# Placement of the first two u-row broadcast loads in the GpSimd queue's first-layer store loop

A Trainium2 kernel in raw Bass, reviewed for correctness before it was run.

## The reference

~~~python
import numpy as np
import jax
import jax.numpy as jnp
def _softmax(x, axis=-1):
    return jax.nn.softmax(x, axis=axis)
def _gelu(x):
    return jax.nn.gelu(x, approximate=True)
def _silu(x):
    return jax.nn.silu(x)
def _sigmoid(x):
    return jax.nn.sigmoid(x)
def _layernorm(x, axis=-1, eps=1e-5):
    m = jnp.mean(x, axis=axis, keepdims=True)
    v = jnp.var(x, axis=axis, keepdims=True)
    return (x - m) / jnp.sqrt(v + eps)
def _scatter_add(tgt, idx, src, axis=0):
    return tgt.at[idx].add(src)
def _segment_sum(src, seg, n):
    return jax.ops.segment_sum(src, seg, n)
kernel_name = 'mk_adj_preln_d2_adj_64_ec429f'
def setup_inputs(seed: int = 0):
    np.random.seed(seed)
    _w = jnp.asarray
    def _rec_inputs():
        import jax
        import jax.numpy as jnp
        _gk = jax.random.key(seed)
        x = -0.001547 + 1.001 * jax.random.normal(jax.random.fold_in(_gk, 1), (8192, 64), jnp.float32)
        _a = jax.random.bernoulli(jax.random.fold_in(_gk, 2), 0.000976562, (8192, 8192))
        _a = jnp.logical_or(_a, jnp.swapaxes(_a, -1, -2))
        _a = jnp.logical_or(_a, jnp.eye(8192, dtype=bool))
        adj = _a.astype(jnp.int32)
        return x, adj
    x, adj = _rec_inputs()
    def _L0_gnn_setup():
        import jax, jax.numpy as jnp
        import numpy as np
        N = 4096
        C = 64
        GDEP = 2
        HID = 32
        ALPHA = 0.2
        NEG_INF = jnp.float32(-9000000000000000.0)
        def _gat_layer(h, adj_mask, W_l, lw, lb, a):
            Wh = h @ W_l
            L1, L2 = (lw[:C], lw[C:])
            u = Wh @ L1 @ a
            v = Wh @ L2 @ a
            c = lb @ a
            e = jax.nn.leaky_relu(u + v.T + c, negative_slope=ALPHA)
            scores = jnp.where(adj_mask, e, NEG_INF)
            att = jax.nn.softmax(scores, axis=1)
            return jax.nn.elu(att @ Wh)
        key = jax.random.key(seed)
        ks = jax.random.split(key, 8)
        x = jax.random.normal(ks[0], (N, C), jnp.float32)
        adj = jax.random.randint(ks[1], (N, N), 0, 2, jnp.int32)
        W = jax.random.normal(ks[2], (GDEP, C, C), jnp.float32) / np.sqrt(C)
        lin_w = jax.random.normal(ks[3], (GDEP, 2 * C, HID), jnp.float32) / np.sqrt(2 * C)
        lin_b = jnp.zeros((GDEP, HID), jnp.float32)
        attn = jax.random.normal(ks[4], (GDEP, HID, 1), jnp.float32) / np.sqrt(HID)
        mlp_w = jax.random.normal(ks[5], ((GDEP + 1) * C, C), jnp.float32) / np.sqrt((GDEP + 1) * C)
        mlp_b = jnp.zeros((C,), jnp.float32)
        return dict(x=x, adj=adj, W=W, lin_w=lin_w, lin_b=lin_b, attn=attn, mlp_w=mlp_w, mlp_b=mlp_b)
    _L0_gnn_all = _L0_gnn_setup()
    _L0_gnn_in = {k: v for k, v in _L0_gnn_all.items() if k in ('W', 'lin_w', 'lin_b', 'attn', 'mlp_w', 'mlp_b', )}
    del _L0_gnn_all
    def _L1_gnn_setup():
        import jax, jax.numpy as jnp
        import numpy as np
        N = 20000
        F = 64
        O = 64
        key = jax.random.key(seed)
        k1, k2, k3 = jax.random.split(key, 3)
        x = jax.random.normal(k1, (N, F), dtype=jnp.float32)
        adj = jax.random.randint(k2, (N, N), 0, 2, dtype=jnp.int32)
        stdv = float(np.sqrt(6.0 / (2 * F + O)))
        weight = jax.random.uniform(k3, (2 * F, O), dtype=jnp.float32, minval=-stdv, maxval=stdv)
        bias = jnp.zeros((O,), dtype=jnp.float32)
        return {'x': x, 'adj': adj, 'weight': weight, 'bias': bias}
    _L1_gnn_all = _L1_gnn_setup()
    _L1_gnn_in = {k: v for k, v in _L1_gnn_all.items() if k in ('weight', 'bias', )}
    del _L1_gnn_all
    return {
        "x": x,
        "adj": adj,
        "L0_gnn_W": _L0_gnn_in["W"],
        "L0_gnn_lin_w": _L0_gnn_in["lin_w"],
        "L0_gnn_lin_b": _L0_gnn_in["lin_b"],
        "L0_gnn_attn": _L0_gnn_in["attn"],
        "L0_gnn_mlp_w": _L0_gnn_in["mlp_w"],
        "L0_gnn_mlp_b": _L0_gnn_in["mlp_b"],
        "L1_gnn_weight": _L1_gnn_in["weight"],
        "L1_gnn_bias": _L1_gnn_in["bias"],
    }
def reference(x, adj, L0_gnn_W, L0_gnn_lin_w, L0_gnn_lin_b, L0_gnn_attn, L0_gnn_mlp_w, L0_gnn_mlp_b, L1_gnn_weight, L1_gnn_bias):
    import jax
    import jax.numpy as jnp
    def _L0_gnn_ref(x, adj, W, lin_w, lin_b, attn, mlp_w, mlp_b):
        import jax, jax.numpy as jnp
        import numpy as np
        N = 4096
        C = 64
        GDEP = 2
        HID = 32
        ALPHA = 0.2
        NEG_INF = jnp.float32(-9000000000000000.0)
        def _gat_layer(h, adj_mask, W_l, lw, lb, a):
            Wh = h @ W_l
            L1, L2 = (lw[:C], lw[C:])
            u = Wh @ L1 @ a
            v = Wh @ L2 @ a
            c = lb @ a
            e = jax.nn.leaky_relu(u + v.T + c, negative_slope=ALPHA)
            scores = jnp.where(adj_mask, e, NEG_INF)
            att = jax.nn.softmax(scores, axis=1)
            return jax.nn.elu(att @ Wh)
        mask = adj > 0
        h = x
        outs = [h]
        for i in range(GDEP):
            h = ALPHA * x + (1.0 - ALPHA) * _gat_layer(h, mask, W[i], lin_w[i], lin_b[i], attn[i])
            outs.append(h)
        ho = jnp.concatenate(outs, axis=-1)
        return ho @ mlp_w + mlp_b
    def _L1_gnn_ref(x, adj, weight, bias):
        import jax, jax.numpy as jnp
        import numpy as np
        N = 20000
        F = 64
        O = 64
        a = (adj == 1).astype(x.dtype)
        deg = jnp.sum(a, axis=1, keepdims=True)
        x1 = a @ x / deg
        n_x = jnp.concatenate([x1, x], axis=1)
        return n_x @ weight + bias
    h = jnp.maximum(_layernorm(x, axis=-1), 0.0)
    x = x + _L0_gnn_ref(h, adj, L0_gnn_W, L0_gnn_lin_w, L0_gnn_lin_b, L0_gnn_attn, L0_gnn_mlp_w, L0_gnn_mlp_b)
    h = jnp.maximum(_layernorm(x, axis=-1), 0.0)
    x = x + _L1_gnn_ref(h, adj, L1_gnn_weight, L1_gnn_bias)
    return x
_drawn_inputs = setup_inputs
def setup_inputs(seed=0):
    import zlib
    import numpy as np
    out = dict(_drawn_inputs(seed))
    spreads = {'L0_gnn_lin_b': (0.0, 0.8), 'L0_gnn_mlp_b': (0.0, 0.1), 'L1_gnn_bias': (0.0, 0.1)}
    factors = {'L0_gnn_lin_w': 3.44, 'L0_gnn_attn': 3.469}
    for name, (base, spread) in spreads.items():
        noise = np.random.default_rng([zlib.crc32(name.encode()), seed]).standard_normal(out[name].shape)
        drawn = base * np.exp(spread * noise) if base else spread * noise
        out[name] = jnp.asarray(drawn.astype(out[name].dtype))
    for name, factor in factors.items():
        out[name] = (out[name] * factor).astype(out[name].dtype)
    return out
~~~

## The kernel before

This version passed the check below.

Parts that the change does not touch are left out, as marked.

~~~python
import concourse.bass as bass
from concourse import mybir
from contextlib import ExitStack
FP32 = mybir.dt.float32
BF16 = mybir.dt.bfloat16
FP16 = mybir.dt.float16
FP8 = mybir.dt.float8e3
U16 = mybir.dt.uint16
I32 = mybir.dt.int32
U32 = mybir.dt.uint32
U8 = mybir.dt.uint8
ALU = mybir.AluOpType
ACT = mybir.ActivationFunctionType
AX = mybir.AxisListType
RMAX = bass.bass_isa.ReduceOp.max
P = 128
N = 8192
C = 64
CE = C + 1
HID = 32
T = N // P
ALPHA = 0.2
EPS = 1e-5
SHIFT = 60.0
CHJ = 1024
NCH = N // CHJ
QC = CHJ // 256
TC = CHJ // P
RG = 1024
IT = RG // P
NG = N // RG
NT = NG * NCH
PB = CHJ * RG // (4 * P)
LU = QC * NT
WC = 3 * CE
WF = 2 * CE
WO = WC
WR = WC + WF + 1
MC = 2 * C + 1
HC = 2 * C + 2
NW = 3 * HC + C
BITS = (0x01, 0x04, 0x10, 0x40)
BITV = (2.0 ** -6, 2.0 ** -4, 2.0 ** -2, 2.0)
TOP = 16384.0 * BITV[0]
BIG = 2.0 ** 40
WTOP = 512.0
YTOP = 4.0
HTOP = 4096.0
ROOT = 0x5F3759DF
SPLIT_ON, SPLIT_OFF, SPLIT_Y = 5, 3, 3
NA, NP, NS, NO = 3, 4, 8, 6
KB = 1024
# ... lines 53 to 68 left out
def gnn_program(nc, x, adj, w, lin_w, lin_b, attn, mlp_w, mlp_b, w1, bias1, out):
    ctx = ExitStack()
    with ctx:
        def sb(name, shape, dt):
            return ctx.enter_context(nc.sbuf_tensor(name, shape, dt))
        def sem(name):
            return ctx.enter_context(nc.semaphore(name))
        codes_d = nc.dram_tensor("codes_d", (NT, P, PB), U8).ap()
        u_d = nc.dram_tensor("u_d", (2, N), FP32).ap()
        h0_d = nc.dram_tensor("h0_d", (P, T * C), FP32).ap()
        m0_d = nc.dram_tensor("m0_d", (P, T * C), FP32).ap()
        m1_d = nc.dram_tensor("m1_d", (P, T * C), FP32).ap()
        base_d = nc.dram_tensor("base_d", (P, T * C), FP32).ap()
# ... lines 82 to 98 left out
        fac = sb("fac", [P, T], FP32)
        sm = sb("sm", [P, 3 * T], FP32)
        meanw = sb("meanw", [P, CE], FP32)
        ymul = sb("ymul", [P, T], FP32)
        hsum = sb("hsum", [P, 16], FP32)
        hs = sb("hs", [P, 1], FP32)
        pmx = sb("pmx", [P, 2, NG], FP32)
        hmx = sb("hmx", [P, 2, 2], FP32)
        hsc = sb("hsc", [P, 4], FP32)
        hq = sb("hq", [P, 2, 2], FP32)
        cv = sb("cv", [P, 1], FP32)
        nonb = sb("nonb", [P, IT], FP32)
        rd = sb("rd", [P, IT], FP32)
        ln = sb("ln", [P, 6, IT], FP32)
        wcat = sb("wcat", [P, 4 * HC], FP32)
        w16 = sb("w16", [P, 2, 4 * HC], FP16)
        wmx = sb("wmx", [P, 2, 2], FP32)
        mxr = sb("mxr", [2, 1], FP32)
        diag = sb("diag", [2, 2], FP32)
        ones2 = sb("ones2", [2, P], FP32)
        identf = sb("identf", [P, P], FP32)
        wsc = sb("wsc", [P, 8], FP32)
        identb = sb("identb", [P, P], BF16)
        identh = sb("identh", [P, P], FP16)
        la = sb("la", [C, 2, 2], FP32)
        cb = sb("cb", [P, 2], FP32)
        mlpb = sb("mlpb", [P, C], FP32)
        b1b = sb("b1b", [P, C], FP32)
        region = sb("region", [P, 94 * KB], U8)
        bank = [ctx.enter_context(nc.psum_tensor(f"bank{i}", [P, 512], FP32)) for i in range(8)]
        def at(off, n, dt):
            return region[:, off:off + n].bitcast(dt)
        adjb = [at(16 * i * KB, 16 * KB, I32).rearrange("p (t j) -> p t j", j=CHJ) for i in range(NA)]
        code = at(48 * KB, 8 * KB, U8).rearrange("p (t j) -> p t j", j=CHJ)
        packed = at(56 * KB, 2 * KB, U8)
        pt = [at(58 * KB + 2 * i * KB, 2 * KB, U8) for i in range(NP)]
        onb = [at(66 * KB + 2 * i * KB, 2 * KB, U8) for i in range(NS)]
        offb = [at(82 * KB + 2 * i * KB, 2 * KB, U8) for i in range(NO)]
        xq = [at(78 * KB + 4 * ((k + 1) % 4) * KB, 4 * KB, FP32).rearrange("p (t c) -> p t c", c=C) for k in range(4)]
        m0 = [at(78 * KB + 2 * ((k + 2) % 8) * KB, 2 * KB, FP32).rearrange("p (t c) -> p t c", c=C) for k in range(NG)]
        xi = [at(2 * i * KB, 2 * KB, FP32).rearrange("p (t c) -> p t c", c=C) for i in range(2)]
        xb = [packed, at(4 * KB, 2 * KB, U8)]
        part5 = parts[:, :].rearrange("p (t j c) -> p t j c", j=5, c=CE)
        rsum = parts[:, 0:IT * 2 * CE].rearrange("p (t s c) -> p t s c", s=2, c=CE)
        spare = [parts[:, IT * 2 * CE + i * IT * C:IT * 2 * CE + (i + 1) * IT * C].rearrange("p (t c) -> p t c", c=C) for i in range(3)]
        cen, x2b = spare[0], spare[1:3]
        lin = parts[0:C, 0:128].rearrange("p (l k h) -> p l k h", l=2, k=2)
        linp = parts[0:C, 128:256].rearrange("p (l k h) -> p l k h", l=2, k=2)
        wtd = parts[0:C, 256:512].rearrange("p (l c) -> p l c", l=2)
        atb = parts[:, 512:576].rearrange("p (l h) -> p l h", l=2)
        lbb = parts[:, 576:640].rearrange("p (l h) -> p l h", l=2)
        lbp = parts[:, 640:704].rearrange("p (l h) -> p l h", l=2)
        scratch = wsplit[:, :, :].rearrange("p t c -> p (t c)")
        hn = scratch[:, 0:2 * T * C].bitcast(FP32).rearrange("p (t c) -> p t c", c=C)
        hcat0 = scratch[:, 2 * T * C:4 * T * C].bitcast(FP16).rearrange("p (t c) -> p t c", c=2 * C)
        ln0 = sm[:, :].rearrange("p (s t) -> p s t", t=T)
        hsb = att[:, 0:2, :].rearrange("p t c -> p (t c)")
        ee = po[:, :, 0:C]
        sq = ee
        yb = ub[0][:, 0:IT * C].rearrange("p (t c) -> p t c", c=C)
        fin = [hb[0][:, :, :], hb[1][:, :, :]]
        xg = [stg[i][:, :, 2:] for i in range(2)]
        woff = wsplit[:, :, :].bitcast(FP16)
        wf16 = wsplit[:, :, :].rearrange("p t c -> p (t c)")[:, 0:T * MC].bitcast(FP16).rearrange("p (t c) -> p t c", c=MC)
        acc_on = [bank[it // 2][:, (it % 2) * WC:(it % 2 + 1) * WC] for it in range(IT)]
        acc_off = [bank[4 + it // 3][:, (it % 3) * WF:(it % 3 + 1) * WF] for it in range(IT)]
        acc_m = [[bank[3 * h + it // 3][:, (it % 3) * MC:(it % 3 + 1) * MC] for it in range(IT)] for h in range(2)]
        tpb = bank[7]
        winv, ysc, yinv = wsc[:, 5:6], wsc[:, 6:7], wsc[:, 7:8]
        x_v = x.rearrange("(k q p b) c -> k p q (b c)", k=4, p=P, b=2)
        xin_v = x.rearrange("(g q p b) c -> g p q (b c)", g=NG, p=P, b=2)
        out_v = out.rearrange("(g q p b) c -> g p q (b c)", g=NG, p=P, b=2)
        adj_v = adj.rearrange("(g h t p) j -> g h p t j", h=2, t=4, p=P)
        u_v = u_d.rearrange("l (g q p b) -> l g p q b", g=NG, p=P, b=2)
        def grp(k):
            return slice(IT * k, IT * k + IT)
        def quarter(k):
            return slice(16 * k, 16 * k + 16)
        def dgrp(d, k):
            return d.rearrange("p (t c) -> p t c", c=C)[:, grp(k), :]
        def pairs(ap):
            return ap.rearrange("p (q b) c -> p q (b c)", b=2)
        def wide(v, n=C):
            return v.unsqueeze(2).to_broadcast([P, IT, n])
        def wide16(v):
            return v.unsqueeze(2).to_broadcast([P, 16, C])
        MORDER = [(0, c) for c in range(6)] + [(1, c) for c in range(6)] + [(0, 6), (0, 7), (1, 6), (1, 7)] + \
                 [(g, c) for g in range(2, NG) for c in range(NCH)]
        x_in = [sem(f"x_loaded{k}") for k in range(4)]
        wts_a, wts, const = sem("attention_weights_loaded"), sem("weights_loaded"), sem("constants_made")
        wch, la_s, wt_p, wt_s, wa_p = sem("weight_chain"), sem("lin_attn_made"), sem("w_transposed"), sem("wt_copied"), sem("w_attn_product")
        wx_r, wqs, w_ready = sem("weight_max_parts"), sem("weight_scale_chain"), sem("weights_split")
        mx_t, mx_d, mx_b = sem("max_transposed"), sem("max_diagonal"), sem("max_spread")
        s_cen, s_sq, hn_r, hi0_r, cat0_r, h0_st = (sem("centred"), sem("squares"), sem("h0_ready"), sem("h0_high"), sem("h0_split"),
                                                   sem("h0_stored"))
        h_r, hi_r, cat_r = sem("h_ready"), sem("h_high"), sem("h_split")
        m0_st, m_st = [sem(f"m0_stored{k}") for k in range(NG)], [sem(f"m1_stored{i}") for i in range(2)]
        tT, hT_r, mm_done, mm_out, mm_v, d_r = (sem("h_transposed"), sem("ht_ready"), sem("products"), sem("products_taken"),
                                                sem("products_taken_by_vector"), sem("v_u_ready"))
        u_r, bv_r, w_first = sem("u_ready"), sem("v_scaled"), sem("first_tiles_split")
        u_st = [sem(f"u_stored{i}") for i in range(2)]
        ub_in = [sem(f"u_loaded{i}") for i in range(2)]
        vm, ea, eb, bch, scl = sem("max_parts"), sem("exp_args"), sem("exps"), sem("scale_chain"), sem("scaled")
        w_on, w_off, sch, w_y = sem("on_side_split"), sem("off_side_split"), sem("split_chain"), sem("y_split")
        sp_a, sp_h, sp_b, sp_m = sem("split_scaled"), sem("split_high"), sem("split_rest"), sem("split_middle")
        hs_r, mw_p, mw_r = sem("h_sum"), sem("mean_product"), sem("mean_ready")
        sgn, on_r, off_r, on_done, off_done = sem("ramps"), sem("on_ready"), sem("off_ready"), sem("on_used"), sem("off_used")
        on_sum, off_sum = sem("on_sums_done"), sem("off_sums_done")
        on_out = [sem(f"on_sums_taken{l}") for l in range(2)]
        off_out = [sem(f"off_sums_taken{l}") for l in range(2)]
        adj_in = [sem(f"adj_loaded{i}") for i in range(NA)]
        c_st = [sem(f"codes_stored{i}") for i in range(NP)]
        coded, pairs_r, packed_r, tp_done, p_in = sem("coded"), sem("pairs_packed"), sem("packed"), sem("codes_transposed"), sem("codes_taken")
        c_in = [sem(f"codes_loaded{i}") for i in range(NP)]
        red, ech, mn_r, ex_r = sem("sums_added"), sem("row_chain"), sem("exp_arg"), sem("exp_done")
        clip = sem("exp_arg_clipped")
        hg_in = [sem(f"h0_loaded{i}") for i in range(2)]
        xg_in = [sem(f"m0_m1_loaded{i}") for i in range(2)]
        xi_in = [sem(f"x_again_loaded{i}") for i in range(2)]
        g_cat, g_tT, g_hT, g_mm, g_x2, xm_r = sem("h2_split"), sem("h2_transposed"), sem("h2t_ready"), sem("h2_product"), sem("x2_ready"), sem("x_m0_m1_added")
        q_cat, q_tT, q_hT, q_mm, q_out = sem("h3_split"), sem("h3_transposed"), sem("h3t_ready"), sem("h3_products"), sem("h3_products_taken")
        lch, base_r = sem("norm_chain"), sem("base_ready")
        base_st = [sem(f"base_stored{i}") for i in range(2)]
        mixed, eq, used, summed, taken, mch = sem("mixed"), sem("equal_one"), sem("eq_used"), sem("mean_sums_done"), sem("mean_sums_taken"), sem("mean_chain")
        bs_in = [sem(f"base_loaded{i}") for i in range(2)]
        o_r, o_st = sem("out_ready"), [sem(f"out_stored{i}") for i in range(2)]
        NWA, NWT = 16 * 6, 16 * 8
        def nth(l, c):
            return c if l == 0 else NCH - 2 + c
        def columns(buf, it, b):
            return buf.bitcast(FP8).rearrange("k (h p r b) -> k h r b p", h=IT // 2, r=2, b=2)[:, it // 2, it % 2, b, :]
        with nc.Block() as block:
            @block.sync
            def _(sp):
                for k in range(4):
                    sp.dma_start(pairs(xq[k]), x_v[k]).then_inc(x_in[k], 16)
                for hf in range(2):
                    sp.dma_start(wcat[C * hf:C * (hf + 1), 0:2 * HC].rearrange("c (l x) -> c l x", x=HC)[:, :, 0:C],
                                 w.rearrange("l c o -> c l o")).then_inc(wts_a, 16)
                for k in range(2):
                    sp.dma_start(lin[:, :, k, :], lin_w[:, C * (1 - k):C * (2 - k), :].rearrange("l c h -> c l h")).then_inc(wts_a, 16)
                sp.dma_start(atb, attn.rearrange("l h o -> l (h o)").partition_broadcast(P)).then_inc(wts_a, 16)
                sp.dma_start(lbb, lin_b.partition_broadcast(P)).then_inc(wts_a, 16)
                for m in range(2 * NT):
                    n, h = m // 2, m % 2
                    g, c = n // NCH, n % NCH
                    if m >= NA:
                        sp.wait_ge(coded, m - NA + 1)
                    sp.dma_start(adjb[m % NA], adj_v[g, h, :, :, c * CHJ:(c + 1) * CHJ]).then_inc(adj_in[m % NA], 16)
                for n in range(NT):
                    M = NT + n
                    sp.wait_ge(off_r, 4 * (M - NP) + 4)
                    if n == 0:
                        for i in range(NP):
                            sp.wait_ge(c_st[i], 16 * len(range(i, NT, NP)))
                    sp.dma_start(pt[M % NP], codes_d[n]).then_inc(c_in[M % NP], 16)
                for i in range(NT):
                    g, c = MORDER[i]
                    M = 2 * NT + i
                    if i < NP:
                        sp.wait_ge(off_r, 4 * (M - NP) + 4)
                    else:
                        sp.wait_ge(mixed, i - NP + 1)
                    sp.dma_start(pt[M % NP], codes_d[g * NCH + c]).then_inc(c_in[M % NP], 16)
            @block.gpsimd
            def _(pool):
                nc.gpsimd.memset(identf[:, :], 0.0).then_inc(const, 1)
                nc.gpsimd.memset(ones2[:, :], 1.0).then_inc(const, 1)
                nc.gpsimd.memset(hw[:, :, C:CE], 1.0).then_inc(const, 1)
                nc.gpsimd.memset(meanw[:, C:CE], 1.0).then_inc(const, 1)
                nc.gpsimd.memset(wcat[:, 2 * HC + C:2 * HC + C + 2], 0.0).then_inc(const, 1)
                for q in range(QC):
                    by_q = fac[:, :].rearrange("p (c q b) -> p c q b", q=QC, b=2)
                    nc.gpsimd.memset(by_q[:, :, q, :], 1.0 / BITV[q]).then_inc(const, 1)
                pool.wait_ge(const, 5 + QC)
                nc.gpsimd.affine_select(out=identf[:, :], in_=identf[:, :], compare_op=ALU.not_equal, fill=1.0,
                                        base=0, pattern=[[-1, P]], channel_multiplier=1).then_inc(const, 1)
                pool.wait_ge(const, 6 + QC)
                nc.gpsimd.tensor_copy(identb[:, :], identf[:, :]).then_inc(const, 1)
                nc.gpsimd.tensor_copy(identh[:, :], identf[:, :]).then_inc(const, 1)
                def store_u(X):
                    l, k = X // NG, X % NG
                    pool.wait_ge(u_r, 3 * X + 3 if l == 0 else 2 * NG + X + 1)
                    pool.dma_start(u_v[l, k], vu[:, 1, grp(k)].rearrange("p (q b) -> p q b", b=2)).then_inc(u_st[X % 2], 16)
                def load_u(G):
                    pool.wait_ge(u_st[G % 2], 16 * 4 if 2 <= G < NG else 16 * (G // 2 + 1))
                    if G >= 2:
                        pool.wait_ge(sgn, 4 * NCH * (G - 1))
                    l, g = G // NG, G % NG
                    pool.dma_start(ub[G % 2][:, :], u_d[l, g * RG:(g + 1) * RG].partition_broadcast(P)).then_inc(ub_in[G % 2], 16)
                def load_h0(E):
                    pool.wait_ge(h0_st, 16 * 4)
                    if E >= 2:
                        pool.wait_ge(h_r, E - 1)
                    pool.dma_start(hg[E % 2][:, :, :], dgrp(h0_d, E % NG)).then_inc(hg_in[E % 2], 16)
                for k in range(4):
                    pool.wait_ge(hn_r, k + 1)
                    pool.dma_start(h0_d.rearrange("p (t c) -> p t c", c=C)[:, quarter(k), :], hn[:, quarter(k), :]).then_inc(h0_st, 16)
                for k in range(NG):
                    store_u(k)
                    if k < 2:
                        load_u(k)
                    pool.wait_ge(mm_out, 3 * k + 3)
                    pool.dma_start(dgrp(m0_d, k), m0[k]).then_inc(m0_st[k], 16)
                load_h0(0)
                load_h0(1)
                for e in range(NG):
                    if e + 2 < NG:
                        load_u(e + 2)
                    X = NG + e
                    store_u(X)
                    pool.wait_ge(d_r, X + 1)
                    pool.dma_start(dgrp(m1_d, e), xg[X % 2]).then_inc(m_st[X % 2], 16)
                    if e == NG - 3:
                        load_u(NG)
                    if e == NG - 2:
                        load_u(NG + 1)
                    load_h0(e + 2)
                def load_x(e):
                    if e == 0:
                        pool.wait_ge(d_r, 2 * NG)
                        for k in range(NG):
                            pool.wait_ge(m0_st[k], 16)
                        for i in range(2):
                            pool.wait_ge(m_st[i], 16 * NG // 2)
                    else:
                        pool.wait_ge(xm_r, e)
                    pool.dma_start(pairs(xi[e % 2]), xin_v[e]).then_inc(xi_in[e % 2], 16)
                    pool.dma_start(xg[0], dgrp(m0_d, e)).then_inc(xg_in[0], 16)
                    pool.dma_start(xg[1], dgrp(m1_d, e)).then_inc(xg_in[1], 16)
                def store_base(e):
                    pool.wait_ge(base_r, e + 1)
                    pool.dma_start(dgrp(base_d, e), x2b[e % 2]).then_inc(base_st[e % 2], 16)
                load_x(0)
                for e in range(NG):
                    if e + 2 < NG:
                        load_u(NG + e + 2)
                    if e >= 2:
                        store_base(e - 2)
                    if e + 1 < NG:
                        load_x(e + 1)
                    if e + 2 < NG:
                        load_h0(NG + e + 2)
                store_base(NG - 2)
                store_base(NG - 1)
                for i in range(2):
                    pool.wait_ge(base_st[i], 16 * NG // 2)
                for g in range(NG):
                    if g >= 2:
                        pool.wait_ge(o_st[g % 2], 16 * (g // 2))
                    pool.dma_start(fin[g % 2], dgrp(base_d, g)).then_inc(bs_in[g % 2], 16)
            @block.scalar
            def _(act):
                def squares(k):
                    act.wait_ge(s_cen, k + 1)
                    if k == 0:
                        act.wait_ge(const, 5 + QC)
                    nc.scalar.activation(hw[:, quarter(k), 0:C], hn[:, quarter(k), :], ACT.Square).then_inc(s_sq, 1)
                def high0(k):
                    act.wait_ge(hn_r, k + 1)
                    nc.scalar.activation(hcat0[:, quarter(k), 0:C], hn[:, quarter(k), :], ACT.Copy).then_inc(hi0_r, 1)
                def high(X):
                    act.wait_ge(h_r, X - NG + 1)
                    if X >= NG + 2:
                        act.wait_ge(tT, X - 1)
                    nc.scalar.activation(hcat[X % 2][:, :, 0:C], hb[X % 2][:, :, :], ACT.Copy, scale=hq[:, 0, 0:1]).then_inc(hi_r, 1)
                def take_ht(X, tb):
                    act.wait_ge(tT, X + 1)
                    if X >= 2:
                        act.wait_ge(mm_done, 3 * (X - 1))
                    nc.scalar.activation(hT[X % 2][:, :], tb[:, :].bitcast(FP16), ACT.Copy, accum_out=hsum[:, X:X + 1]).then_inc(hT_r, 1)
                def products(X, r, pb):
                    nt = min(3, IT - 3 * r)
                    t0 = IT * (X % NG) + 3 * r
                    pv = pb[:, 0:nt * HC].rearrange("p (t c) -> p t c", c=HC)
                    act.wait_ge(mm_done, 3 * X + r + 1)
                    if X < NG:
                        nc.scalar.activation(hw[:, t0:t0 + nt, 0:C], pv[:, :, 0:C], ACT.Copy, scale=winv)
                        nc.scalar.activation(m0[X][:, 3 * r:3 * r + nt, :], pv[:, :, C + 2:], ACT.Copy, scale=winv).then_inc(mm_out, 1)
                        return
                    if X >= NG + 2 and r == 0:
                        act.wait_ge(d_r, X - 1)
                        act.wait_ge(m_st[X % 2], 16 * ((X - NG) // 2))
                    if r == 0:
                        act.wait_ge(w_on, NCH)
                        act.wait_ge(w_off, NCH)
                    nc.scalar.activation(hw[:, t0:t0 + nt, 0:C], pv[:, :, 0:C], ACT.Copy, scale=hq[:, 0, 1:2])
                    nc.scalar.activation(stg[X % 2][:, 3 * r:3 * r + nt, :], pv[:, :, C:HC], ACT.Copy, scale=hq[:, 0, 1:2]).then_inc(mm_out, 1)
                def exps(l):
                    act.wait_ge(ea, l + 1)
                    nc.scalar.activation(expv[:, :, :], expv[:, :, :], ACT.Exp)
                    nc.scalar.activation(rowf[:, :, :], rowf[:, :, :], ACT.Exp).then_inc(eb, 1)
                def ramps(l, n, q):
                    U = LU * l + 4 * n + q
                    g, c = n // NCH, n % NCH
                    G = NG * l + g
                    if U >= NS:
                        act.wait_ge(on_done, U - NS + 1)
                        act.wait_ge(off_r, U - NS + 1)
                    elif U >= NO:
                        act.wait_ge(m0_st[U], 16)
                    if q == 0 and c == 0:
                        act.wait_ge(ub_in[G % 2], 16 * (G // 2 + 1))
                    if q == 0 and g == 0 and l == 0:
                        act.wait_ge(bv_r, 1)
                    if q == 0 and g == 0 and l == 1:
                        act.wait_ge(d_r, NG + c + 1)
                    sv = onb[U % NS].rearrange("k (i b) -> k b i", b=2)
                    for b in range(2):
                        t = c * TC + 2 * q + b
                        last = nc.scalar.activation(sv[:, b, :], ub[G % 2][:, :], ACT.Relu, bias=bigv[l][:, t:t + 1], scale=BIG)
                    last.then_inc(sgn, 1)
                def take_codes(n):
                    act.wait_ge(tp_done, n + 1)
                    if n >= NP:
                        act.wait_ge(off_r, 4 * (n - NP) + 4)
                        act.wait_ge(c_st[n % NP], 16 * (n // NP))
                    nc.scalar.activation(pt[n % NP].bitcast(U16), tpb[:, :].bitcast(U16), ACT.Copy).then_inc(p_in, 1)
                def store_codes(n):
                    act.wait_ge(p_in, n + 1)
                    act.dma_start(codes_d[n], pt[n % NP]).then_inc(c_st[n % NP], 16)
                def scaled_sums(e):
                    if e > 0:
                        act.wait_ge(red, e)
                    for it in range(IT):
                        if it % 2 == 0:
                            act.wait_ge(on_sum, 4 * e + it // 2 + 1)
                        t = IT * e + it
                        nc.scalar.activation(part5[:, it, 0:3, :], acc_on[it].rearrange("p (j c) -> p j c", c=CE), ACT.Copy,
                                             scale=rowf[:, t, 0:1]).then_inc(on_out[0], 1)
                    for it in range(IT):
                        if it % 3 == 0:
                            act.wait_ge(off_sum, 3 * e + it // 3 + 1)
                        t = IT * e + it
                        nc.scalar.activation(part5[:, it, 3:5, :], acc_off[it].rearrange("p (j c) -> p j c", c=CE), ACT.Copy,
                                             scale=rowf[:, t, 1:2]).then_inc(off_out[0], 1)
                def row_exp(E):
                    act.wait_ge(mn_r, E + 1)
                    if E < NG - 1:
                        nc.scalar.activation(ee, att[:, :, :], ACT.Relu, scale=-1.0).then_inc(clip, 1)
                        act.wait_ge(clip, E + 1)
                    nc.scalar.activation(ee, ee, ACT.Exp, scale=-1.0 if E < NG - 1 else 1.0).then_inc(ex_r, 1)
                def cast_high(l, c):
                    act.wait_ge(sp_a, 2 * nth(l, c))
                    nc.scalar.activation(wsplit[:, grp(c), 0:CE], av[:, :, :], ACT.Copy)
                    nc.scalar.activation(woff[:, grp(c), WO:WO + CE], po[:, :, :], ACT.Copy).then_inc(sp_h, 1)
                def cast_middle(l, c):
                    act.wait_ge(sp_b, nth(l, c))
                    nc.scalar.activation(wsplit[:, grp(c), CE:2 * CE], bb[:, :, :], ACT.Copy).then_inc(sp_m, 1)
                for hf in range(2):
                    rows = slice(C * hf, C * (hf + 1))
                    act.dma_start(wcat[rows, 0:3 * HC].rearrange("c (l x) -> c l x", x=HC)[:, :, C + 2:HC],
                                  mlp_w.rearrange("(l c) o -> c l o", c=C)).then_inc(wts, 16)
                    act.dma_start(wcat[rows, 2 * HC:2 * HC + C], w1[0:C, :]).then_inc(wts, 16)
                    act.dma_start(wcat[rows, 3 * HC:3 * HC + C], w1[C:2 * C, :]).then_inc(wts, 16)
                act.dma_start(mlpb[:, :], mlp_b.partition_broadcast(P)).then_inc(wts, 16)
                act.dma_start(b1b[:, :], bias1.partition_broadcast(P)).then_inc(wts, 16)
                for k in range(4):
                    squares(k)
                for k in range(4):
                    high0(k)
                for k in range(NG + 1):
                    if k < NG:
                        take_ht(k, bank[6 + k % 2])
                    if k >= 1:
                        for r in range(3):
                            products(k - 1, r, bank[3 * ((k - 1) % 2) + r])
                take_codes(0)
                store_codes(0)
                exps(0)
                for n in range(NT):
                    g, r = n // NCH, n % NCH
                    ramps(0, n, 0)
                    if g == 0 and r > 0:
                        cast_high(0, r)
                    ramps(0, n, 1)
                    if n + 1 < NT:
                        take_codes(n + 1)
                    if r == 5 and g > 0:
                        high(NG + g - 1)
                    ramps(0, n, 2)
                    if n + 1 < NT:
                        store_codes(n + 1)
                    if g == 0 and r > 0:
                        cast_middle(0, r)
                    ramps(0, n, 3)
                    if g > 0 and r == 7:
                        products(NG + g - 1, 0, tpb)
                    if g > 1 and r < 2:
                        products(NG + g - 2, r + 1, tpb)
                    if g > 0 and r == 0:
                        scaled_sums(g - 1)
                    if g > 0 and r == 3:
                        row_exp(g - 1)
                    if g > 0 and r == 6:
                        take_ht(NG + g - 1, tpb)
                X = 2 * NG - 2
                ramps(1, 0, 0)
                ramps(1, 0, 1)
                products(X, 1, tpb)
                ramps(1, 0, 2)
                products(X, 2, tpb)
                row_exp(NG - 1)
                high(X + 1)
                ramps(1, 0, 3)
# ... lines 504 to 524 left out
            def _(dve):
# ... lines 526 to 736 left out
                def on_mask(l, n, q):
                    U = LU * l + 4 * n + q
# ... lines 739 to 742 left out
                def off_mask(l, n, q):
                    U = LU * l + 4 * n + q
# ... lines 745 to 751 left out
                def codes_in(n):
                    M = NT + n
# ... lines 754 to 1006 left out
                def high_2(e):
                    E = NG + e
# ... lines 1009 to 1187 left out
                def mix(i):
                    M = 2 * NT + i
# ... lines 1190 to 1194 left out
                def pick(i, q):
                    u = 4 * i + q
                    V = 2 * LU + u
# ... lines 1198 to 1308 left out
            def _(pe):
# ... lines 1310 to 1374 left out
                def unit(l, n, q):
                    g, c = n // NCH, n % NCH
                    U, G = LU * l + 4 * n + q, NG * l + g
# ... lines 1378 to 1399 left out
                def last_units(l, n):
                    U = LU * l + 4 * n
# ... lines 1402 to 1454 left out
                for n in range(NT):
# ... lines 1456 to 1468 left out
                    if g > 0 and r >= 6:
                        X = NG + g - 1
                        multiply_h(X, r - 6, tpb)
                        b7.append((mm_out, 3 * X + r - 5))
                    if g > 1 and r == 0:
                        X = NG + g - 2
# ... lines 1475 to 1481 left out
                X = 2 * NG - 2
# ... lines 1483 to 1535 left out
                def mean_unit(u):
                    i, q = u // 4, u % 4
                    g, c = MORDER[i]
                    V = 2 * LU + u
# ... lines 1540 to 1597 left out
_INS = ["x", "adj", "L0_gnn_W", "L0_gnn_lin_w", "L0_gnn_lin_b", "L0_gnn_attn", "L0_gnn_mlp_w", "L0_gnn_mlp_b",
        "L1_gnn_weight", "L1_gnn_bias"]
def kernel(**inputs):
# ... lines 1601 to 1606 left out
    for name in _INS:
        a = _np.ascontiguousarray(inputs[name])
        arrays[f"in_{name}"] = a
        args.append(nc.dram_tensor(f"in_{name}", a.shape, _mybir.dt.from_np(a.dtype), kind="ExternalInput").ap())
    o = nc.dram_tensor("out_0", (N, C), FP32, kind="ExternalOutput").ap()
# ... lines 1612 to 1615 left out
~~~

## The change

The first-layer loop on the GpSimd queue stores each group's u values to `u_d` and its `m0` tile to `m0_d`. The two broadcast loads that fill `ub[0]` and `ub[1]` for the first ramps move two trips later and go behind the `m0` store of their trip. By then the u stores they read from should have landed, so the queue need not stall on a store it has only just issued. The ramps do not start until all eight groups are through, so the rows still arrive in time.

~~~diff
--- before.py
+++ after.py
@@ -295,12 +295,12 @@
                     pool.wait_ge(hn_r, k + 1)
                     pool.dma_start(h0_d.rearrange("p (t c) -> p t c", c=C)[:, quarter(k), :], hn[:, quarter(k), :]).then_inc(h0_st, 16)
                 for k in range(NG):
                     store_u(k)
-                    if k < 2:
-                        load_u(k)
                     pool.wait_ge(mm_out, 3 * k + 3)
                     pool.dma_start(dgrp(m0_d, k), m0[k]).then_inc(m0_st[k], 16)
+                    if 2 <= k < 4:
+                        load_u(k - 2)
                 load_h0(0)
                 load_h0(1)
                 for e in range(NG):
                     if e + 2 < NG:
~~~

## The check

The check is the build for the chip, then a run in the instruction-level simulator with its race detector on. The run must end, and the outputs must be finite and agree with the reference within bounds. The ways it can end:

A. it passes
B. a data race: two accesses to the same memory (SBUF, PSUM or DRAM) that nothing orders, a PSUM bank conflict among them
C. a semaphore race: a wait that different increments can meet, or an increment or clear that is not ordered with a wait and can change what the wait sees
D. deadlock or hang: instructions wait on each other for ever, whether the build finds the cycle, the simulator stops, or the run times out
E. NaN or inf turns up in an output or on the way
F. wrong values: finite, but they differ from the reference by more than the check allows
G. a read of memory that was never written or still holds another tile's data, or an access out of bounds
H. the build refuses the kernel: no space, an operand or instruction that the hardware rules do not allow, or a check of the builder such as low-precision accumulation
I. the chip stops the program with an error

## The review, before the run

**What moves.** `load_u(0)` now runs at k = 2 and `load_u(1)` at k = 3, each after `pool.dma_start(dgrp(m0_d, k), m0[k])`. The waits inside `load_u` are unchanged.

**Deadlock.** At k = 2 the queue waits for `mm_out >= 9`, and at k = 3 for 12. ScalarE raises `mm_out` in its `products` loop, which ends before the first `ramps(0, 0, 0)` waits on `ub_in[0]`. No visible wait on `ub_in` comes before those products, so there is no cycle. Safe.

**ub buffers.** `load_u(0)` and `load_u(1)` are still the first loads into their slots. `load_u(2)` still waits for `sgn >= 4 * NCH`. The alias `yb = ub[0]` appears to belong to later phases. `ub_in` counts stay at 16 per load in the same order. Safe.

**m0 tiles.** `m0_st[k]` is one semaphore per group and still gets exactly 16. The waits `act.wait_ge(m0_st[U], 16)` for U = 6 and 7 are unaffected. Safe.

**u_d ranges.** `store_u(2)` writes `u_d[0]` from 2048 to 3071, while `load_u(0)` reads 0 to 1023. These stores do not overlap the load. The load depends only on `store_u(0)`.

**u_st counts.** `store_u(X)` increments `u_st[X % 2]` by 16. `load_u(G)` waits for `16 * 4 if 2 <= G < NG else 16 * (G // 2 + 1)`, which is 16 for G = 0 and G = 1.

Before the change, the queue reached the wait for `u_st[0] >= 16` with only `store_u(0)` issued. The queue blocked there, so `store_u(2)` could not be issued until the wait had passed. The value 16 had one meaning.

After the change, the order on the queue is `store_u(0)`, `store_u(1)`, `store_u(2)`, the `m0[2]` store, then the wait for `u_st[0] >= 16`. Two DMAs now feed that semaphore, up to a total of 32. For `load_u(1)`, `store_u(1)` and `store_u(3)` both feed `u_st[1]`, again up to 32 against a wait for 16.

The Trainium skill's page "DMA: Bandwidth & Descriptors" says that up to 16 engines each post +1 independently, and that two in-flight DMAs sharing a semaphore can let a wait pass before the earlier one has landed. For example, 10 increments from `store_u(0)` and 6 from `store_u(2)` make 16. The broadcast would then read parts of `u_d` that are not yet written.

**Does anything else order store 0 before store 2?** `store_u(2)` waits for `u_r >= 9`, which says that u was computed and nothing about a DMA finishing. The `mm_out` waits concern ScalarE copies. The queue no longer waits on `u_st` between the two stores. Sharing a DMA queue does not order completions. Each layer-0 store reads its own `grp(k)` columns of `vu`, so VectorE has no visible reason to wait on `u_st` there.

The `16 * 4` case for G from 2 to 7 fits this reading. Those loads run after all four stores of a parity are issued, so they wait for the full 64. G = 0 and 1 kept a partial count because they sat directly behind their own store. The change removes that condition and keeps the count.

**Remaining doubt.** The layer-1 wait for 80 at G = 8 also comes after stores 8, 10 and 12 are issued, and that version passed. It must rest on ordering in the parts left out, such as a VectorE wait before `vu` is rewritten, or on a lenient detector. If the detector treats same-queue DMA completions as ordered, this change passes too. In simulated time `store_u(0)` probably lands well before `store_u(2)`, so wrong numbers are unlikely. The order is still unproven for a detector that tracks it.

**Least trusted place:** `pool.wait_ge(u_st[G % 2], ...)` as reached from `load_u(k - 2)`.

A 0.13, B 0.08, C 0.74, D 0.02, E 0.005, F 0.01, G 0.01, H 0.005, I 0.00

Forecast: C

## The result

The version failed with a semaphore race.

~~~text
SemaphoreRace: Pool (I-614) waits for semaphore $146 u_stored0 >= 16, which can be met by Pool (I-602) (incremented it to 16) and also by Pool (I-610) (incremented it to 32): on hardware the wait may pass after either.
~~~

## The repair

A later version passed the same check. Against the failing version:

~~~diff
--- before.py
+++ after.py
@@ -292,20 +292,20 @@
                         pool.wait_ge(h_r, E - 1)
                     pool.dma_start(hg[E % 2][:, :, :], dgrp(h0_d, E % NG)).then_inc(hg_in[E % 2], 16)
                 for k in range(4):
                     pool.wait_ge(hn_r, k + 1)
                     pool.dma_start(h0_d.rearrange("p (t c) -> p t c", c=C)[:, quarter(k), :], hn[:, quarter(k), :]).then_inc(h0_st, 16)
                 for k in range(NG):
                     store_u(k)
                     pool.wait_ge(mm_out, 3 * k + 3)
                     pool.dma_start(dgrp(m0_d, k), m0[k]).then_inc(m0_st[k], 16)
-                    if 2 <= k < 4:
-                        load_u(k - 2)
+                    if 1 <= k < 3:
+                        load_u(k - 1)
                 load_h0(0)
                 load_h0(1)
                 for e in range(NG):
                     if e + 2 < NG:
                         load_u(e + 2)
                     X = NG + e
                     store_u(X)
                     pool.wait_ge(d_r, X + 1)
                     pool.dma_start(dgrp(m1_d, e), xg[X % 2]).then_inc(m_st[X % 2], 16)
~~~

## Why

**The fault.** These lines cause it:

`if 2 <= k < 4:`
`load_u(k - 2)`

`load_u` is unchanged, and its wait for G = 0 and G = 1 is `16 * (G // 2 + 1)`, which is 16. The stores that feed the semaphore come from `store_u`, with `.then_inc(u_st[X % 2], 16)`. Every even X therefore feeds `u_st[0]` and every odd X feeds `u_st[1]`.

In the failing version the GpSimd queue runs `store_u(0)`, `store_u(1)`, `store_u(2)`, the third `m0` store, and then the wait of `load_u(0)`. Between the two even stores the queue waits on `u_r` and `mm_out`. Those say that u was computed and that the products were taken. Neither says that the DMA of `store_u(0)` has finished.

So two DMAs that nothing shown orders can both be in flight on `u_st[0]`, with a total of 32 against a wait for 16. The message says this: one Pool instruction "incremented it to 16", another "incremented it to 32", and "on hardware the wait may pass after either". In program order the first two increments of `u_st[0]` belong to `store_u(0)` and `store_u(2)`. The only wait for 16 on it in the GpSimd queue is that of `load_u(0)`, because G from 2 to 7 waits for 64 and the even G from 8 up wait for 80 or more.

`load_u(1)`, then at k = 3, stood the same way behind `store_u(1)` and `store_u(3)` on `u_st[1]`. The tool reported only the first case.

Before the change `load_u(0)` directly followed `store_u(0)`. The queue blocked at the wait, and `store_u(2)` could not be issued until it had passed.

**The repair.** The condition becomes `if 1 <= k < 3:` with `load_u(k - 1)`. The counts are now:

- At k = 1, `store_u(0)` and `store_u(1)` are issued. `u_st[0]` can reach 16 only through `store_u(0)`, and `store_u(2)` comes after the wait on the same queue.
- At k = 2, stores 0, 1 and 2 are issued. `u_st[1]` can reach 16 only through `store_u(1)`, and `store_u(3)` comes after the wait.

Each wait again has one possible meaning, and that meaning is that the rows it needs have landed. This cures the race and does not merely silence the check. It also keeps part of the delay: each load stands one trip later than in the original version. The place of the load behind the `m0` store has nothing to do with the fault, since the repaired version keeps it.

Keeping the loads at k = 2 and 3 and waiting there for 32 should also be sound, since 32 is the full total of the stores issued on that semaphore by then (not run).

**Not settled.** `load_u(NG)` waits for 80 on `u_st[0]` at e = 5, when stores 8, 10 and 12 have been issued and the total can reach 112. Both passing versions contain this. Presumably some ordering that the checker accepts holds those stores apart, but no printed line shows it.

## On a chip

It could do harm: the Trainium skill's page "DMA: Bandwidth & Descriptors" reports, as measured on trn2, that two DMAs in flight on one semaphore can fill a partial count before the earlier one has landed. The broadcast into `ub[0]` or `ub[1]` could then read rows of `u_d` not yet written and give wrong ramps. Nothing shown says how often this would happen, and the queue's waits for the products of two further groups lie between the store and the wait, so it may be rare.

## The review in hindsight

The forecast was right. The deciding step was to list, on one queue, every store issued before each `load_u` wait and to compare the total with the count: up to 32 against 16 on `u_st[0]`. It then asked whether any wait between the two even stores proves that the first had finished, and found that `u_r` and `mm_out` do not.

The review left open whether the detector treats DMA completions on one queue as ordered. The run answers that: both increments named in the message are Pool's, and it did not accept them as ordered. The review also raised the layer-1 wait for 80, which the printed lines still do not explain. No real flaw stands out.

## What to carry to other kernels

When a wait on a DMA semaphore moves later in its queue, recount every DMA that has been issued on that semaphore by the new place. A partial count is not to be trusted where a later DMA on the semaphore may have been issued before the DMAs being counted are known to have finished. In this loop, where each trip stores before it loads and two semaphores alternate, a load one trip behind its store still precedes the next store of the same parity, but at two trips that store is already issued. A blocking wait may be what separates two increments, so moving it can remove an ordering as well as a stall.
